# A change to a kernel

A Trainium2 kernel in Tile for eight cores. Each change is traced through the code before it is run; then its result is given, and at the end why.

## The inputs

From the reference program:

~~~python
kernel_name = 'mk_adaln_d1_jaxref_r8_d33931'
~~~

The reference program's inputs, by name, type and shape, before any split over the cores:

~~~text
L0_attn_x: bfloat16 [2, 1024, 256]
L0_attn_weight_qkv: bfloat16 [3072, 256]
L0_attn_weight_proj: bfloat16 [256, 2048]
L0_ffn_SU_ug: bfloat16 [256]
L0_ffn_SU_dp: bfloat16 [1024]
L0_ffn_Wscale_ug: bfloat16 [2048]
L0_ffn_Wscale_dp: bfloat16 [256]
L0_ffn_W_up: bfloat16 [1024, 256]
L0_ffn_W_gate: bfloat16 [1024, 256]
L0_ffn_W_down: bfloat16 [256, 1024]
L0_c: bfloat16 [2, 256]
L0_wmod: bfloat16 [256, 1536]
~~~

## The kernel

This version passes the check below.

~~~python
import contextlib
import numpy as np
import ml_dtypes
import concourse.bass as bass
from concourse import mybir
BF = mybir.dt.bfloat16
F32 = mybir.dt.float32
ALU = mybir.AluOpType
ACTF = mybir.ActivationFunctionType
G8 = [list(range(8))]
SCALE = 1.0 / float(np.sqrt(128.0))
def input_shard_spec():
    all8 = ("core_a", "core_b", "hbm")
    grp = ("core_b", "hbm")
    return {
        "L0_attn_x": ("core_a", None, None),
        "L0_c": ("core_a", None),
        "L0_attn_weight_qkv": (grp, None),
        "L0_attn_weight_proj": (None, grp),
        "L0_ffn_W_up": (all8, None),
        "L0_ffn_W_gate": (all8, None),
        "L0_ffn_W_down": (all8, None),
    }
def _hadamard(n):
    h = np.ones((1, 1), np.float32)
    while h.shape[0] < n:
        h = np.block([[h, h], [h, -h]])
    return h
def _consts():
    had = _hadamard(128)
    k = np.arange(128)
    mask = np.where(k[None, :] >= k[:, None], 3.0e38, 0.0).astype(np.float32)
    sel = np.zeros((128, 4, 128), np.float32)
    for r in range(8):
        for p in range(16):
            for blk in range(4):
                sel[r * 16 + p, blk, (r // 4) * 64 + blk * 16 + p] = 1.0
    return np.concatenate([mask, had, -had, sel.reshape(128, 512)], axis=1).astype(ml_dtypes.bfloat16)
def kernel(tc, ins, outs):
    nc = tc.nc
    out = outs[0]
    iddram = nc.inline_tensor(np.eye(128, dtype=np.float32).astype(ml_dtypes.bfloat16), name="kident")
    cdram = nc.inline_tensor(_consts(), name="kconsts")
    with contextlib.ExitStack() as es:
        cp = es.enter_context(tc.tile_pool(name="const", bufs=1))
        wk = es.enter_context(tc.tile_pool(name="work", bufs=2))
        wo = es.enter_context(tc.tile_pool(name="wo", bufs=3))
        pp = es.enter_context(tc.tile_pool(name="pp", bufs=6))
        psS = es.enter_context(tc.psum_pool(name="psS", bufs=2))
        psO = es.enter_context(tc.psum_pool(name="psO", bufs=4))
        psM = es.enter_context(tc.psum_pool(name="psM", bufs=2))
        es.enter_context(tc.manual_schedule())
        def mps(name="m", dt=F32, w=512):
            return psM.tile([128, w], dt, name=name, tag="m")
        def sps(name="s", dt=F32, w=512):
            return psS.tile([128, w], dt, name=name, tag="s")
        def ops(name="o", dt=F32, w=258):
            return psO.tile([128, w], dt, name=name, tag="o")
        xt = cp.tile([128, 8, 256], BF, name="xt")
        xr = ins["L0_attn_x"][0].rearrange("(t p) f -> p t f", p=128)
        cc2 = cp.tile([128, 2], BF, name="cc2")
        ident = cp.tile([128, 128], BF, name="ident")
        wm = cp.tile([128, 2, 1536], BF, name="wm")
        wmr = ins["L0_wmod"].rearrange("(t p) f -> p t f", p=128)
        wq = cp.tile([128, 6, 256], BF, name="wq")
        kc = cp.tile([128, 896], BF, name="kc")
        mask = kc[:, 0:128]
        had = kc[:, 128:256]
        nhad = kc[:, 256:384]
        sel = kc[:, 384:896].rearrange("p (b t) -> p b t", b=4)
        rows = cp.tile([14, 128], BF, name="rows")
        wug = cp.tile([128, 2, 256], BF, name="wug")
        wdn = cp.tile([32, 1024], BF, name="wdn")
        wp = cp.tile([128, 2, 512], BF, name="wp")
        nc.sync.dma_start(out=xt[:, 0:2, :], in_=xr[:, 0:2, :])
        nc.sync.dma_start(out=cc2[:], in_=ins["L0_c"][0].rearrange("(t p) -> p t", p=128))
        nc.sync.dma_start(out=xt[:, 2:4, :], in_=xr[:, 2:4, :])
        nc.sync.dma_start(out=ident[:], in_=iddram[:, :])
        nc.sync.dma_start(out=wq[:], in_=ins["L0_attn_weight_qkv"].rearrange("(t p) f -> p t f", p=128))
        nc.sync.dma_start(out=wm[:, :, 0:512], in_=wmr[:, :, 0:512])
        nc.sync.dma_start(out=xt[:, 4:8, :], in_=xr[:, 4:8, :])
        nc.sync.dma_start(out=kc[:], in_=cdram[:, :])
        nc.sync.dma_start(out=wm[:, :, 512:1536], in_=wmr[:, :, 512:1536])
        nc.sync.dma_start(out=rows[0:8, :], in_=ins["L0_ffn_SU_dp"].rearrange("(t f) -> t f", f=128))
        nc.sync.dma_start(out=rows[8:10, :], in_=ins["L0_ffn_SU_ug"].rearrange("(t f) -> t f", f=128))
        nc.sync.dma_start(out=rows[10:12, :], in_=ins["L0_ffn_Wscale_dp"].rearrange("(t f) -> t f", f=128))
        pid = nc.sync.partition_id()
        ws = ins["L0_ffn_Wscale_ug"].rearrange("(u t f) -> u t f", u=2, f=128)
        nc.sync.dma_start(out=rows[12:14, :], in_=ws[:, bass.ds(pid, 1), :].rearrange("u t f -> (u t) f"))
        nc.sync.dma_start(out=wp[:], in_=ins["L0_attn_weight_proj"].rearrange("(t p) f -> p t f", p=128))
        nc.sync.dma_start(out=wug[:, 0, :], in_=ins["L0_ffn_W_up"][:, :])
        nc.sync.dma_start(out=wug[:, 1, :], in_=ins["L0_ffn_W_gate"][:, :])
        nc.sync.dma_start(out=wdn[:], in_=ins["L0_ffn_W_down"][:, :])
        wrm = cp.tile([128, 512], BF, name="wrm")
        nc.vector.memset(wrm[:], 0.0)
        tl = cp.tile([128, 1], F32, name="tl")
        nc.scalar.activation(tl[:], wrm[:, 0:1], ACTF.Tanh)
        vS = cp.tile([128, 8, 130], BF, name="vS")
        nc.vector.memset(vS[:, :, 128:130], 1.0)
        wps = mps("warm")
        def warm(n, w=512):
            for _ in range(n):
                nc.tensor.matmul(wps[:, 0:w], lhsT=wrm[:, 0:128], rhs=wrm[:, 0:w], start=True, stop=True)
        warm(9)
        stats = cp.tile([128, 8, 6], F32, name="stats")
        mv = cp.tile([128, 8, 2], F32, name="mv")
        rstd = cp.tile([128, 8], F32, name="rstd")
        ve = cp.tile([128, 8], F32, name="ve")
        nhalf = cp.tile([128, 8], F32, name="nhalf")
        nc.gpsimd.memset(nhalf[:], -0.5)
        nmr = cp.tile([128, 8], F32, name="nmr")
        xn = cp.tile([128, 8, 256], BF, name="xn")
        hT = cp.tile([128, 2, 1024], BF, name="hT")
        qT = cp.tile([128, 8, 4, 128], BF, name="qT")
        kT = cp.tile([128, 1024], BF, name="kT")
        wqT = cp.tile([128, 2, 768], BF, name="wqT")
        modT = cp.tile([128, 12], F32, name="modT")
        g1a = cp.tile([128, 2], F32, name="g1a")
        def ln_stats(j, n=2):
            for t in range(2 * j, 2 * j + n):
                nc.vector.bn_stats(stats[:, t, :], xt[:, t, :])
            for t in range(2 * j, 2 * j + n):
                nc.vector.bn_aggr(mv[:, t, :], stats[:, t, :])
            s = slice(2 * j, 2 * j + n)
            nc.vector.tensor_scalar(ve[:, s], mv[:, s, 1], 1e-5, None, ALU.add)
            nc.gpsimd.tensor_tensor(rstd[:, s], ve[:, s], nhalf[:, s], ALU.pow)
        def norm_dve(t):
            nc.vector.tensor_scalar(xn[:, t, :], xt[:, t, :], mv[:, t, 0:1], rstd[:, t:t + 1], ALU.subtract, ALU.mult)
        def norm_act(t):
            nc.vector.scalar_tensor_tensor(nmr[:, t:t + 1], mv[:, t, 0:1], -1.0, rstd[:, t:t + 1], ALU.mult, ALU.mult)
            nc.scalar.activation(xn[:, t, :], xt[:, t, :], ACTF.Identity, scale=rstd[:, t:t + 1], bias=nmr[:, t:t + 1])
        def ln_transpose(j):
            p0 = ops("xT", BF, 256)
            p1 = ops("xT", BF, 256)
            for u in range(2):
                for f, ps in ((0, p0), (1, p1)):
                    nc.tensor.transpose(ps[:, u * 128:u * 128 + 128], xn[:, 2 * j + u, f * 128:f * 128 + 128], ident[:])
            nc.scalar.activation(hT[:, 0, j * 256:j * 256 + 256], p0[:], ACTF.Identity, scale=g1a[:, 0:1], bias=modT[:, 0:1])
            nc.vector.tensor_scalar(hT[:, 1, j * 256:j * 256 + 256], p1[:], g1a[:, 1:2], modT[:, 1:2], ALU.mult, ALU.add)
        def k_half(hf):
            tok = slice(hf * 512, hf * 512 + 512)
            ps = ops("k", F32, 512)
            for t in range(2):
                nc.tensor.matmul(ps[:], lhsT=wqT[:, t, 512:640], rhs=hT[:, t, tok], start=(t == 0), stop=(t == 1))
            nc.scalar.copy(kT[:, tok], ps[:])
        def q_half(hf, h):
            tok = slice(hf * 512, hf * 512 + 512)
            ps = ops("q", F32, 512)
            for t in range(2):
                nc.tensor.matmul(ps[:], lhsT=wqT[:, t, h * 128:h * 128 + 128], rhs=hT[:, t, tok], start=(t == 0), stop=(t == 1))
            dst = qT[:, 4 * hf:4 * hf + 4, h, :]
            src = ps[:].rearrange("p (b q) -> p b q", b=4)
            if hf == 0 or h != 3:
                nc.scalar.copy(dst, src)
            else:
                nc.vector.tensor_copy(dst, src)
        def v_half(hf):
            ps = ops("v", F32, 512)
            for m in range(4):
                for t in range(2):
                    nc.tensor.matmul(ps[:, m * 128:m * 128 + 128], lhsT=hT[:, t, hf * 512 + m * 128:hf * 512 + m * 128 + 128], rhs=wqT[:, t, 640:768], start=(t == 0), stop=(t == 1))
            nc.vector.tensor_copy(vS[:, 4 * hf:4 * hf + 4, 0:128], ps[:].rearrange("p (m d) -> p m d", m=4))
        ln_stats(0)
        ch = cp.tile([128, 2], F32, name="ch")
        nc.vector.tensor_scalar(ch[:], cc2[:], 0.5, None, ALU.mult)
        th = cp.tile([128, 2], F32, name="th")
        nc.scalar.activation(th[:], cc2[:], ACTF.Tanh, scale=0.5)
        scT = cp.tile([128, 2], BF, name="scT")
        nc.vector.scalar_tensor_tensor(scT[:], th[:], 1.0, ch[:], ALU.add, ALU.mult)
        ps = mps("mod1")
        ln_stats(1)
        pws = []
        for t in range(2):
            pw = sps("wt", BF, 768)
            for m in range(6):
                nc.tensor.transpose(pw[:, m * 128:m * 128 + 128], wq[:, m, t * 128:t * 128 + 128], ident[:])
            pws.append(pw)
        norm_act(1)
        norm_dve(0)
        nc.scalar.copy(wqT[:, 0, :], pws[0][:])
        nc.vector.tensor_copy(wqT[:, 1, :], pws[1][:])
        for o in range(4):
            for t in range(2):
                nc.tensor.matmul(ps[:, o:o + 1], lhsT=wm[:, t, o * 128:o * 128 + 128], rhs=scT[:, t:t + 1], start=(t == 0), stop=(t == 1))
        nc.vector.tensor_scalar(g1a[:], ps[:, 2:4], 1.0, None, ALU.add)
        nc.vector.tensor_copy(modT[:, 0:4], ps[:, 0:4])
        norm_dve(2)
        norm_dve(3)
        ln_transpose(0)
        warm(1)
        ln_transpose(1)
        warm(1)
        ln_stats(2)
        ln_stats(3)
        for t in range(4, 8):
            norm_dve(t)
        k_half(0)
        q_half(0, 0)
        q_half(0, 1)
        q_half(0, 2)
        q_half(0, 3)
        v_half(0)
        vec = cp.tile([128, 14], F32, name="vec")
        def t_vec():
            ps = mps("vt", BF, 16)
            nc.tensor.transpose(ps[:, 0:14], rows[:], ident[0:14, 0:14])
            nc.vector.tensor_copy(vec[:], ps[:, 0:14])
        def clamp_gate(dst, src, tmp):
            nc.gpsimd.tensor_scalar(tmp, src, 0.0, 2.0, ALU.is_ge, ALU.mult)
            nc.gpsimd.tensor_scalar(tmp, tmp, -1.0, None, ALU.add)
            nc.gpsimd.tensor_tensor(dst, src, tmp, ALU.mult)
            nc.gpsimd.tensor_scalar(dst, dst, 0.25, None, ALU.max)
            nc.gpsimd.tensor_tensor(dst, dst, tmp, ALU.mult)
        def diag(dst, col):
            nc.gpsimd.tensor_tensor(dst, ident[:], col.broadcast_to([128, 128]), ALU.mult)
        gate = cp.tile([128, 12], F32, name="gate")
        gtmp = cp.tile([128, 12], F32, name="gtmp")
        dga = cp.tile([128, 2, 128], BF, name="dga")
        pay = cp.tile([128, 784], BF, name="pay")
        nc.vector.memset(pay[:, 780:784], 0.0)
        def t_mod():
            ps = mps("mod2")
            for o in range(4, 12):
                for t in range(2):
                    nc.tensor.matmul(ps[:, o:o + 1], lhsT=wm[:, t, o * 128:o * 128 + 128], rhs=scT[:, t:t + 1], start=(t == 0), stop=(t == 1))
            nc.vector.tensor_copy(modT[:, 4:12], ps[:, 4:12])
            clamp_gate(gate[:, 4:12], modT[:, 4:12], gtmp[:, 4:12])
            for t in range(2):
                diag(dga[:, t, :], gate[:, 4 + t:5 + t])
        def t_payx():
            gw = wk.tile([128, 6], F32, name="gw")
            nc.gpsimd.tensor_scalar(gw[:, 0:2], modT[:, 8:10], 1.0, None, ALU.add)
            nc.gpsimd.tensor_copy(gw[:, 2:4], modT[:, 6:8])
            nc.gpsimd.tensor_tensor(gw[:, 4:6], gate[:, 10:12], vec[:, 10:12], ALU.mult)
            nc.gpsimd.tensor_copy(pay[:, 768:774], gw[:])
            nc.gpsimd.tensor_tensor(pay[:, 774:780], gw[:], pay[:, 768:774], ALU.subtract)
        wpT = cp.tile([128, 4, 256], BF, name="wpT")
        def t_wp(pr):
            ps = mps("wpt")
            for h in range(2):
                for t in range(2):
                    nc.tensor.matmul(ps[:, h * 256 + t * 128:h * 256 + t * 128 + 128], lhsT=wp[:, t, (2 * pr + h) * 128:(2 * pr + h) * 128 + 128], rhs=dga[:, t, :], start=True, stop=True)
            nc.scalar.copy(wpT[:, 2 * pr:2 * pr + 2, :], ps[:].rearrange("p (h f) -> p h f", h=2))
        dg = cp.tile([128, 2, 128], BF, name="dg")
        wt1 = cp.tile([128, 2, 256], BF, name="wt1")
        wd1 = cp.tile([128, 256], BF, name="wd1")
        bt = [cp.tile([128, 8, 32], F32, name="bt%d" % s) for s in range(4)]
        wall = cp.tile([128, 8, 784], BF, name="wall")
        def t_dg():
            for u in range(2):
                diag(dg[:, u, :], vec[:, 12 + u:13 + u])
        def t_wt1():
            ps = mps("wt1p")
            for t in range(2):
                for u in range(2):
                    nc.tensor.matmul(ps[:, t * 256 + u * 128:t * 256 + u * 128 + 128], lhsT=wug[:, u, t * 128:t * 128 + 128], rhs=dg[:, u, :], start=True, stop=True)
            nc.scalar.copy(wt1[:], ps[:].rearrange("p (t f) -> p t f", t=2))
        def t_wdt():
            ps = mps("wdt", BF, 256)
            for b in range(8):
                nc.tensor.transpose(ps[:, b * 32:b * 32 + 32], wdn[:, b * 128:b * 128 + 128], ident[0:32, 0:32])
            nc.vector.tensor_copy(wd1[:], ps[:])
        def t_wh():
            ps = mps("wh")
            for a in range(2):
                for t in range(2):
                    nc.tensor.matmul(ps[:, a * 256:a * 256 + 256], lhsT=(nhad if a == 1 and t == 1 else had), rhs=wt1[:, t, :], start=(t == 0), stop=(t == 1))
            for a in range(2):
                nc.vector.tensor_scalar(pay[:, a * 256:a * 256 + 256], ps[:, a * 256:a * 256 + 256], vec[:, 8 + a:9 + a], 1.0 / 16.0, ALU.mult, ALU.mult)
        def t_wdh():
            ps = mps("wdh", F32, 256)
            nc.tensor.matmul(ps[:], lhsT=had, rhs=wd1[:], start=True, stop=True)
            nc.vector.tensor_scalar(bt[0][:].rearrange("p b o -> p (b o)"), ps[:], 1.0 / 32.0, None, ALU.mult)
            for s in range(3):
                src = bt[s][:].rearrange("p (a c d) o -> p c a (d o)", c=2, d=1 << s)
                dst = bt[s + 1][:].rearrange("p (a c d) o -> p c a (d o)", c=2, d=1 << s)
                nc.gpsimd.tensor_tensor(dst[:, 0], src[:, 0], src[:, 1], ALU.add)
                nc.gpsimd.tensor_tensor(dst[:, 1], src[:, 0], src[:, 1], ALU.subtract)
            nc.gpsimd.tensor_tensor(pay[:, 512:768].rearrange("p (b o) -> p b o", b=8), bt[3][:], vec[:, 0:8].unsqueeze(2).broadcast_to([128, 8, 32]), ALU.mult)
        def exch(dst, src, **pat):
            with tc.collective(replica_groups=G8, shared_outs=[dst], sems=1) as cc:
                (recv,) = cc.sems
                inc = cc.remote_dma_broadcast_einops(dst, src, remote_sem=recv, **pat)
                cc.wait_inc(recv, inc, acquire=[dst])
        def t_wgather():
            exch(wall[:], pay[:], repeat="R p f -> S p R f")
        GB = cp.tile([128, 256], F32, name="GB")
        gcol = cp.tile([128, 2, 4, 64], BF, name="gcol")
        mx = cp.tile([128, 2, 4], F32, name="mx")
        def t_gcol():
            nc.vector.tensor_tensor(mx[:], wall[:, 0:8:4, 768:772], wall[:, 0:8:4, 774:778], ALU.add)
            for b in range(2):
                for hl in range(2):
                    nc.gpsimd.tensor_copy(gcol[:, b, 2 * hl:2 * hl + 2], wall[:, 4 * b, 772 + 6 * hl:774 + 6 * hl].unsqueeze(2).broadcast_to([128, 2, 64]))
        def t_GB():
            ps = mps("gb", F32, 256)
            for b in range(2):
                for t in range(2):
                    for hl in range(2):
                        nc.tensor.matmul(ps[64 * b:64 * b + 64, t * 128:t * 128 + 128], lhsT=gcol[:, b, 2 * hl + t, :], rhs=ident[:], start=(hl == 0), stop=(hl == 1))
            nc.scalar.copy(GB[:], ps[:])
        rl = cp.tile([128, 8, 4], F32, name="rl")
        part = [cp.tile([128, 4, 256], BF, name="part%d" % c) for c in range(2)]
        rec = [cp.tile([128, 1024], BF, name="rec%d" % c) for c in range(2)]
        order = [3, 0, 1, 4, 2, 5, 6, 7]
        units = []
        for i in order:
            ks = list(range(i))
            ks.insert((i + 1) // 2, i)
            for n, k in enumerate(ks):
                units.append((i, k, n == 0, n == len(ks) - 1))
        P = {}
        O = {}
        def emit_qk(u):
            i, k, first, last = units[u]
            s = sps()
            nc.tensor.matmul(s[:], lhsT=kT[:, k * 128:k * 128 + 128], rhs=qT[:, i].rearrange("p h q -> p (h q)"), start=True, stop=True)
            p = pp.tile([128, 4, 128], BF, name="p", tag="p")
            nc.scalar.activation(p[:].rearrange("p h q -> p (h q)"), s[:], ACTF.Exp, scale=SCALE)
            if k == i:
                nc.vector.tensor_tensor(p[:], p[:], mask.unsqueeze(1).broadcast_to([128, 4, 128]), ALU.min)
            P[u] = p
        def emit_pv(u):
            i, k, first, last = units[u]
            if first:
                O[i] = [ops(), ops()]
            p = P.pop(u)
            for h in range(4):
                o = O[i][h // 2]
                nc.tensor.matmul(o[:, (h % 2) * 129:(h % 2) * 129 + 129], lhsT=p[:, h, :], rhs=vS[:, k, 0:129], start=(first and h % 2 == 0), stop=(last and h % 2 == 1), skip_group_check=True)
            if last:
                on = wo.tile([128, 4, 128], BF, name="on", tag="on")
                for j in range(2):
                    ov = O[i][j][:].rearrange("p (h d) -> p h d", h=2)
                    nc.vector.reciprocal(rl[:, i, 2 * j:2 * j + 2], ov[:, :, 128])
                    nc.vector.tensor_tensor(on[:, 2 * j:2 * j + 2, :], ov[:, :, 0:128], rl[:, i, 2 * j:2 * j + 2].unsqueeze(2).broadcast_to([128, 2, 128]), ALU.mult)
                return on
        def emit_tr(i, on):
            pt = mps("oT", BF)
            for h in range(4):
                nc.tensor.transpose(pt[:, h * 128:h * 128 + 128], on[:, h, :], ident[:])
            ot = wk.tile([128, 4, 128], BF, name="ot", tag="ot")
            nc.vector.tensor_copy(ot[:].rearrange("p h q -> p (h q)"), pt[:])
            return ot
        def emit_proj(i, ot):
            pj = mps("pj", F32, 256)
            for h in range(4):
                nc.tensor.matmul(pj[:], lhsT=ot[:, h, :], rhs=wpT[:, h, :], start=(h == 0), stop=(h == 3))
            nc.vector.scalar_tensor_tensor(part[i // 4][:, i % 4, :], xt[:, i, :], 0.25, pj[:], ALU.mult, ALU.add)
        def finish_last(i, on):
            ots = []
            for j in range(2):
                pt = mps("oT", BF, 256)
                for h in range(2):
                    nc.tensor.transpose(pt[:, h * 128:h * 128 + 128], on[:, 2 * j + h, :], ident[:])
                ot = wk.tile([128, 2, 128], BF, name="otl", tag="otl")
                (nc.scalar.copy if j == 0 else nc.vector.tensor_copy)(ot[:].rearrange("p h q -> p (h q)"), pt[:])
                ots.append(ot)
            pj = ops("pj", F32, 256)
            for h in range(4):
                nc.tensor.matmul(pj[:], lhsT=ots[h // 2][:, h % 2, :], rhs=wpT[:, h, :], start=(h == 0), stop=(h == 3))
            nc.vector.scalar_tensor_tensor(part[i // 4][:, i % 4, :], xt[:, i, :], 0.25, pj[:], ALU.mult, ALU.add)
        class Ffn:
            def __init__(self, c):
                self.c = c
            def sel(self):
                px = mps("x1", F32, 256)
                rv = rec[self.c][:].rearrange("p (b f) -> p b f", b=4)
                for b in range(4):
                    nc.tensor.matmul(px[:], lhsT=sel[:, b, :], rhs=rv[:, b, :], start=(b == 0), stop=(b == 3))
                st = wk.tile([128, 6], F32, name="st", tag="st")
                m2 = wk.tile([128, 4], F32, name="m2", tag="m2")
                nc.vector.bn_stats(st[:], px[:])
                nc.vector.bn_aggr(m2[:, 0:2], st[:])
                nc.vector.tensor_scalar(m2[:, 3:4], m2[:, 1:2], 1e-5, None, ALU.add)
                nc.gpsimd.tensor_tensor(m2[:, 2:3], m2[:, 3:4], nhalf[:, 0:1], ALU.pow)
                self.px = px
                self.xn2 = wk.tile([128, 256], BF, name="xn2", tag="xn2")
                nc.vector.tensor_scalar(self.xn2[:], px[:], m2[:, 0:1], m2[:, 2:3], ALU.subtract, ALU.mult)
            def tr(self):
                pts = [mps("x2T", BF, 128), ops("x2T", BF, 128)]
                for t in range(2):
                    nc.tensor.transpose(pts[t][:], self.xn2[:, t * 128:t * 128 + 128], ident[:])
                self.h2 = wk.tile([128, 2, 128], BF, name="h2", tag="h2")
                for t in range(2):
                    for b in range(2):
                        wx = mx[:, b, :]
                        src = pts[t][:, b * 64:b * 64 + 64]
                        dst = self.h2[:, t, b * 64:b * 64 + 64]
                        if t == 0:
                            nc.scalar.activation(dst, src, ACTF.Identity, scale=wx[:, t:t + 1], bias=wx[:, 2 + t:3 + t])
                        else:
                            nc.vector.tensor_scalar(dst, src, wx[:, t:t + 1], wx[:, 2 + t:3 + t], ALU.mult, ALU.add)
                self.x1 = wk.tile([128, 256], F32, name="x1", tag="x1")
                nc.scalar.copy(self.x1[:], self.px[:])
                self.gT = wk.tile([128, 8, 128], BF, name="gT", tag="gT")
            def _ug(self, dst, n, off):
                for r in range(2):
                    for t in range(2):
                        nc.tensor.matmul(dst[:, r * 128:r * 128 + 128], lhsT=wall[:, 2 * n + r, t * 256 + off:t * 256 + off + 128], rhs=self.h2[:, t, :], start=(t == 0), stop=(t == 1))
            def gate(self, n):
                pg = sps("pg", F32, 256)
                self._ug(pg, n, 128)
                self.sg = wo.tile([128, 256], F32, name="sg", tag="sg")
                nc.scalar.activation(self.sg[:], pg[:], ACTF.Silu)
            def up(self, n):
                pu = ops("pu", F32, 256)
                self._ug(pu, n, 0)
                nc.vector.tensor_tensor(self.gT[:, 2 * n:2 * n + 2, :].rearrange("p r q -> p (r q)"), self.sg[:], pu[:], ALU.mult)
            def down(self, n):
                if n == 0:
                    self.py = ops("py", F32, 256)
                py = self.py
                for k in (2 * n, 2 * n + 1):
                    nc.tensor.matmul(py[:].rearrange("p (r o) -> p r o", r=8), lhsT=self.gT[:, k, :], rhs=wall[:, :, 512 + k * 32:544 + k * 32], start=(k == 0), stop=(k == 7))
            def fin(self):
                    py = self.py
                    y1 = wk.tile([128, 256], F32, name="y1", tag="y1")
                    nc.vector.tensor_tensor(y1[:], py[:], GB[:], ALU.mult)
                    self.yo = wk.tile([128, 256], BF, name="yo", tag="yo")
                    nc.vector.tensor_tensor(self.yo[:], y1[:], self.x1[:], ALU.add)
            def gather(self):
                c = self.c
                ev = cp.tile([128, 8, 256], BF, name="ev%d" % c)
                exch(ev[:], self.yo[:], repeat="R p f -> S p R f")
                for b in range(2):
                    dst = out[b, c * 512:c * 512 + 512, :].rearrange("(q r) f -> q r f", r=8)
                    nc.sync.dma_start(out=dst, in_=ev[b * 64:b * 64 + 64])
        fa, fb = Ffn(0), Ffn(1)
        nu = len(units)
        todo = {u: [] for u in range(nu + 12)}
        def at(u, f):
            todo[u].append(f)
        at(0, lambda: ln_transpose(2))
        at(0, lambda: ln_transpose(3))
        at(1, lambda: k_half(1))
        at(1, lambda: q_half(1, 0))
        at(1, t_vec)
        at(1, t_mod)
        at(1, t_dg)
        at(2, lambda: q_half(1, 1))
        at(2, lambda: q_half(1, 2))
        at(3, lambda: q_half(1, 3))
        at(3, lambda: v_half(1))
        at(4, t_wdt)
        at(5, lambda: t_wp(0))
        at(6, lambda: t_wp(1))
        at(7, t_wdh)
        at(9, t_wt1)
        at(10, t_payx)
        at(11, t_wh)
        at(13, t_wgather)
        at(27, t_gcol)
        at(27, fa.sel)
        at(30, t_GB)
        at(31, fa.tr)
        emit_qk(0)
        emit_qk(1)
        for u in range(nu):
            if u + 2 < nu:
                emit_qk(u + 2)
            on = emit_pv(u)
            if on is not None:
                i = units[u][0]
                cell = {}
                def f_tr(i=i, on=on, cell=cell):
                    cell["ot"] = emit_tr(i, on)
                def f_pj(i=i, cell=cell):
                    emit_proj(i, cell["ot"])
                if u < nu - 1:
                    at(u + 3, f_tr)
                    at(u + 6, f_pj)
                    if i == 2:
                        at(u + 6, lambda: exch(rec[0][:], part[0][:].rearrange("p b f -> p (b f)"), rearrange="R (p S) f -> S (R p) f"))
                else:
                    last = (lambda: finish_last(i, on),)
            for f in todo[u]:
                f()
        for u in range(nu, nu + 12):
            for f in todo[u]:
                f()
        nc.scalar.activation(tl[:], wrm[:, 0:1], ACTF.Silu)
        nc.scalar.activation(tl[:], wrm[:, 0:1], ACTF.Silu)
        fa.gate(0)
        last[0]()
        fa.up(0)
        exch(rec[1][:], part[1][:].rearrange("p b f -> p (b f)"), rearrange="R (p S) f -> S (R p) f")
        fa.gate(1)
        fa.up(1)
        fa.gate(2)
        fa.up(2)
        fa.gate(3)
        fa.up(3)
        fa.down(0)
        fa.down(1)
        fb.sel()
        fa.down(2)
        fa.down(3)
        for _ in range(4):
            nc.tensor.matmul(fa.px[:], lhsT=wrm[:, 0:128], rhs=wrm[:, 0:256], start=True, stop=True)
        fb.tr()
        fa.fin()
        fa.gather()
        for n in range(4):
            fb.gate(n)
            fb.up(n)
        for n in range(4):
            fb.down(n)
        fb.fin()
        fb.gather()
~~~

## The check

Each version is built for the chip and then run in the instruction-level simulator with its race detector on. The run must end, and the outputs must be finite and agree with the reference within bounds. A version can fail by a data race, a semaphore race, a deadlock, NaN or inf, wrong values, a read of memory that it has not written, or a refusal by the build. The simulator fills memory that was never written with NaN and refuses most reads of bytes that still belong to an earlier tile. Tile gives a tile its slot at its first write; tiles of one tag take their slots in the order in which the code first writes them, while other ready work may be reordered; a deadlock over slots is found when the kernel is built.

## Change 1, to the kernel above

~~~diff
--- before.py
+++ after.py
@@ -45,11 +45,13 @@
         cp = es.enter_context(tc.tile_pool(name="const", bufs=1))
         wk = es.enter_context(tc.tile_pool(name="work", bufs=2))
         wo = es.enter_context(tc.tile_pool(name="wo", bufs=3))
+        ep = es.enter_context(tc.tile_pool(name="ep", bufs=1))
         pp = es.enter_context(tc.tile_pool(name="pp", bufs=6))
         psS = es.enter_context(tc.psum_pool(name="psS", bufs=2))
         psO = es.enter_context(tc.psum_pool(name="psO", bufs=4))
         psM = es.enter_context(tc.psum_pool(name="psM", bufs=2))
-        es.enter_context(tc.manual_schedule())
+        ms = contextlib.ExitStack()
+        ms.enter_context(tc.manual_schedule())
         def mps(name="m", dt=F32, w=512):
             return psM.tile([128, w], dt, name=name, tag="m")
         def sps(name="s", dt=F32, w=512):
@@ -360,6 +362,23 @@
             for h in range(4):
                 nc.tensor.matmul(pj[:], lhsT=ots[h // 2][:, h % 2, :], rhs=wpT[:, h, :], start=(h == 0), stop=(h == 3))
             nc.vector.scalar_tensor_tensor(part[i // 4][:, i % 4, :], xt[:, i, :], 0.25, pj[:], ALU.mult, ALU.add)
+        okc = cp.tile([128, 8, 4], F32, name="okc")
+        oks = cp.tile([128, 1], F32, name="oks")
+        okb = cp.tile([128, 1], BF, name="okb")
+        onec = cp.tile([128, 128], BF, name="onec")
+        nc.gpsimd.memset(onec[:], 1.0)
+        def check_sums():
+            nc.vector.tensor_scalar(okc[:], rl[:], 1e-20, None, ALU.is_ge)
+            nc.vector.scalar_tensor_tensor(okc[:], rl[:], 1e20, okc[:], ALU.is_le, ALU.mult)
+            nc.vector.reduce_sum(oks[:], okc[:].rearrange("p b h -> p (b h)"), axis=mybir.AxisListType.X)
+            nc.vector.tensor_copy(okb[:], oks[:])
+        badf = cp.tile([128, 1], BF, name="badf")
+        def count_bad():
+            pc = ops("cnt", F32, 2)
+            nc.tensor.matmul(pc[:, 0:1], lhsT=onec[:], rhs=okb[:], start=True, stop=True)
+            nc.vector.tensor_scalar(badf[:], pc[:, 0:1], 4095.5, None, ALU.is_lt)
+        def put_flag(yo):
+            nc.gpsimd.tensor_copy(yo[:, 256:258], badf[:].broadcast_to([128, 2]))
         class Ffn:
             def __init__(self, c):
                 self.c = c
@@ -417,15 +436,17 @@
                     py = self.py
                     y1 = wk.tile([128, 256], F32, name="y1", tag="y1")
                     nc.vector.tensor_tensor(y1[:], py[:], GB[:], ALU.mult)
-                    self.yo = wk.tile([128, 256], BF, name="yo", tag="yo")
-                    nc.vector.tensor_tensor(self.yo[:], y1[:], self.x1[:], ALU.add)
-            def gather(self):
+                    self.yo = wk.tile([128, 258], BF, name="yo", tag="yo")
+                    nc.vector.tensor_tensor(self.yo[:, 0:256], y1[:], self.x1[:], ALU.add)
+            def gather(self, flag=False):
                 c = self.c
-                ev = cp.tile([128, 8, 256], BF, name="ev%d" % c)
-                exch(ev[:], self.yo[:], repeat="R p f -> S p R f")
+                w = 258 if flag else 256
+                ev = ep.tile([128, 8, w], BF, name="ev%d" % c, tag="ev%d" % c)
+                exch(ev[:], self.yo[:, 0:w], repeat="R p f -> S p R f")
                 for b in range(2):
                     dst = out[b, c * 512:c * 512 + 512, :].rearrange("(q r) f -> q r f", r=8)
-                    nc.sync.dma_start(out=dst, in_=ev[b * 64:b * 64 + 64])
+                    nc.sync.dma_start(out=dst, in_=ev[b * 64:b * 64 + 64, :, 0:256])
+                return ev
         fa, fb = Ffn(0), Ffn(1)
         nu = len(units)
         todo = {u: [] for u in range(nu + 12)}
@@ -487,12 +508,14 @@
         exch(rec[1][:], part[1][:].rearrange("p b f -> p (b f)"), rearrange="R (p S) f -> S (R p) f")
         fa.gate(1)
         fa.up(1)
+        check_sums()
         fa.gate(2)
         fa.up(2)
         fa.gate(3)
         fa.up(3)
         fa.down(0)
         fa.down(1)
+        count_bad()
         fb.sel()
         fa.down(2)
         fa.down(3)
@@ -500,7 +523,14 @@
             nc.tensor.matmul(fa.px[:], lhsT=wrm[:, 0:128], rhs=wrm[:, 0:256], start=True, stop=True)
         fb.tr()
         fa.fin()
-        fa.gather()
+        put_flag(fa.yo)
+        ev = fa.gather(flag=True)
+        flag = cp.tile([1, 8], mybir.dt.int32, name="flag")
+        fsum = cp.tile([1, 8], F32, name="fsum")
+        nc.gpsimd.tensor_copy(fsum[:], ev[0:1, :, 256])
+        for w in (4, 2, 1):
+            nc.gpsimd.tensor_tensor(fsum[:, 0:w], fsum[:, 0:w], fsum[:, w:2 * w], ALU.add)
+        nc.gpsimd.tensor_copy(flag[:], fsum[:])
         for n in range(4):
             fb.gate(n)
             fb.up(n)
@@ -508,3 +538,51 @@
             fb.down(n)
         fb.fin()
         fb.gather()
+        ms.close()
+        sl = es.enter_context(tc.tile_pool(name="slow", bufs=2))
+        rv = nc.values_load(flag[0:1, 0:1], min_val=0, max_val=8)
+        with tc.If(rv > 0, preferred_fallthrough_block=False):
+            mk = sl.tile([128, 128], F32, name="mk", tag="mk")
+            pm = mps("mk", BF, 128)
+            nc.tensor.transpose(pm[:], mask, ident[:])
+            nc.vector.tensor_scalar(mk[:], pm[:], 1.5e38, 2.0, ALU.subtract, ALU.mult)
+            for i in range(8):
+                n = i + 1
+                on = wo.tile([128, 4, 128], BF, name="on", tag="on")
+                for h in range(4):
+                    sc = sl.tile([128, 1024], F32, name="sc", tag="sc")
+                    for k0 in range(0, n, 4):
+                        w = min(4, n - k0) * 128
+                        ps = sps("ss")
+                        nc.tensor.matmul(ps[:, 0:w], lhsT=qT[:, i, h, :], rhs=kT[:, k0 * 128:k0 * 128 + w], start=True, stop=True)
+                        nc.scalar.copy(sc[:, k0 * 128:k0 * 128 + w], ps[:, 0:w])
+                    nc.vector.tensor_tensor(sc[:, i * 128:n * 128], sc[:, i * 128:n * 128], mk[:], ALU.min)
+                    rm = sl.tile([128, 2], F32, name="rm", tag="rm")
+                    nc.vector.reduce_max(rm[:, 0:1], sc[:, 0:n * 128], axis=mybir.AxisListType.X)
+                    nc.vector.tensor_scalar(rm[:, 1:2], rm[:, 0:1], -SCALE, None, ALU.mult)
+                    pe = sl.tile([128, 1024], BF, name="pe", tag="pe")
+                    nc.scalar.activation(pe[:, 0:n * 128], sc[:, 0:n * 128], ACTF.Exp, scale=SCALE, bias=rm[:, 1:2])
+                    pt = sps("pt", BF, 1024)
+                    for k in range(n):
+                        nc.tensor.transpose(pt[:, k * 128:k * 128 + 128], pe[:, k * 128:k * 128 + 128], ident[:])
+                    pq = sl.tile([128, 1024], BF, name="pq", tag="pq")
+                    nc.vector.tensor_copy(pq[:, 0:n * 128], pt[:, 0:n * 128])
+                    o = ops("os", F32, 129)
+                    for k in range(n):
+                        nc.tensor.matmul(o[:], lhsT=pq[:, k * 128:k * 128 + 128], rhs=vS[:, k, 0:129], start=(k == 0), stop=(k == n - 1))
+                    rs = sl.tile([128, 1], F32, name="rs", tag="rs")
+                    nc.vector.reciprocal(rs[:], o[:, 128:129])
+                    nc.vector.tensor_scalar(on[:, h, :], o[:, 0:128], rs[:], None, ALU.mult)
+                emit_proj(i, emit_tr(i, on))
+            for c in range(2):
+                exch(rec[c][:], part[c][:].rearrange("p b f -> p (b f)"), rearrange="R (p S) f -> S (R p) f")
+            for f in (Ffn(0), Ffn(1)):
+                f.sel()
+                f.tr()
+                for n in range(4):
+                    f.gate(n)
+                    f.up(n)
+                for n in range(4):
+                    f.down(n)
+                f.fin()
+                f.gather()
~~~

### Trace

1. Hunks in order.
 - Pools: `ep` (SBUF, bufs=1) is added; `manual_schedule` moves into its own stack `ms`.
 - Helpers: `okc`, `oks`, `okb`, `onec`, `badf` in `cp`; `check_sums`, `count_bad` (tag "o", pool psO), `put_flag`.
 - `fin`/`gather`: `yo` grows to 258 columns; `ev` moves from `cp` to `ep` under tag `ev0`/`ev1`, 258 wide with the flag; the output DMA reads `0:256`; `ev` is returned.
 - Calls: `check_sums()` after `fa.up(1)`, `count_bad()` after `fa.down(1)`, `put_flag` and `gather(flag=True)`, then `fsum` and `flag` on gpsimd.
 - Tail: `ms.close()`, pool `sl`, `values_load`, and a `tc.If` with a slow attention, two `rec` exchanges, two FFNs and two gathers.

2. Pools and scope. `ms` is closed by hand after `fb.gather()`; the pools stay open in `es`, which outlives the If. `last` is a lambda over the outer `i` and `on`. The tail rebinds both, but `last[0]()` runs before that, after `fa.gate(0)`. The added loop `for w in (4, 2, 1)` touches no captured name. Closed.

3. `check_sums`. It reads `rl[:]`, all 32 columns. Writers: `nc.vector.reciprocal(rl[:, i, 2 * j:2 * j + 2], ...)` for each `i` in `order` (3,0,1,4,2,5,6,7, all eight) and j=0,1. The last unit's reciprocals are emitted in `emit_pv(nu-1)`, before the tail. So every column is written. `okc` is first written by the `is_ge` op and then read and rewritten in place with the same access pattern. `reduce_sum` of 32 ones gives 32 in F32 `oks`; bf16 holds 32 exactly. All are SBUF operands starting at partition 0, so the two-input quadrant hazard does not arise. The Trainium skill warns that a same-engine read after a write needs a semaphore; Tile generates those from the tile accesses.

4. `count_bad`. `lhsT=onec` is [128,128] of ones, memset on gpsimd; `rhs=okb` is [128,1]. The output is [128,1] with value 128*32 = 4096. `4096 < 4095.5` is false, so `badf` is 0. Only column 0 of `pc` is written and only column 0 is read. `pc` has its own bank, since two live tiles never share one, so `start=True` cannot clear the bits of `py`, which is open between `down(1)` and `down(2)`.

5. Does one more "o" tile deadlock psO (4 slots)? The order is pu0, pj or pj/pu0 as emitted, then pu1, pu2, pu3, py, cnt, x2T of fb, and fb's pu0. `last[0]()` precedes `fa.up(0)`, so pj precedes pu0. Each pu and pj is released by a vector op emitted before `down(0)`. py lives until `fa.fin()`. cnt is released by the `badf` op, which waits only for its matmul. x2T is released by `fb.tr`. fb's pu1 would at worst want py's slot, and `fa.fin()` comes before `fb.gate(0)`. Each wait points to earlier code. Closed.

6. `yo`. Columns 0:256 are written by `nc.vector.tensor_tensor(self.yo[:, 0:256], ...)`; 256:258 by `put_flag`, called for `fa` before `fa.gather(flag=True)`. For `fb`, `flag=False` gives w=256 and columns 256:258 are never read. In the If, the new `Ffn` objects also use w=256. No unwritten column is sent. `broadcast_to([128, 2])` on a [128,1] source is legal for gpsimd, SBUF to SBUF.

7. Exchange shape. Source [128,258], destination [128,8,258], pattern `"R p f -> S p R f"`: counts match, 8*258 per partition. A row is 516 bytes, a multiple of 4 but not of 16 or 32. `pay` carries padding from 780 to 784 columns, which raises the question whether the remote DMA wants aligned rows. The DMA rules require element alignment, which holds; the Trainium skill states no larger multiple for a plain copy. The code that lowers `remote_dma_broadcast_einops` is not printed, so a small risk remains.

8. Output DMA. `ev[b*64:b*64+64, :, 0:256]` is [64,8,256], and `dst` is `(q r) f -> q r f` with q=64, r=8, f=256. Shapes agree; partitions step only in dim 0.

9. Flag. `ev[0:1, :, 256]` is [1,8], one value per sender R, all written by the exchange, acquired by `acquire=[dst]`. The adds fold 4, 2, 1: `fsum[:,0:4]+[4:8]`, then 2, then 1. They use partition 0 alone, so one Q7 core does them. `flag` gets all eight columns as int32; `flag[0:1,0:1]` is loaded, 0 within [0, 8]. Every core gathers the same eight values, so all cores branch alike; a split branch around collectives would hang, and it cannot arise here.

10. Does the gpsimd wait on `ev` block something needed? Gpsimd work before it (the pow of `fb.sel`, `put_flag`) is already emitted, and each core's own send in `fa.gather` precedes it. `fb` after it has no gpsimd compute; a send issued there would only be delayed. No cycle.

11. Slow branch, for the build. `pm` BF 128 fits one bank; `pt` BF 1024 is 2048 bytes, exactly one bank; `ss` is F32 512, exactly one. `mk`: bf16 3e38 less 1.5e38, times 2, is about 3e38, below the fp32 maximum; the other entries are -3e38. For i=0, n=1: one score matmul of w=128. For i=4, n=5: k0=0 gives 512 and k0=4 gives 128. For i=7: 512 twice. Transposes write n*128 columns and the copy reads the same. Vector reads at most one PSUM tensor per op.

12. Slots in the branch, now scheduled freely. psS takes ss, (ss), pt per head; each is released by a copy into `sc` or `pq` whose inputs come from earlier tiles of that tag. `sc`, `pe`, `pq` have 2 slots and their consumers come later in the same head. In `sel`/`tr`, px and x2T fill two psM slots, both released in `tr`. No cycle.

13. `ep` reuse. The second `ev0` is 256 wide, sharing the slot of the 258-wide one, with bufs=1. Would a peer overwrite `ev0` while the first output DMA reads it? The exchange names `shared_outs=[dst]`, and peers wait for a collective's ready signals; the local slot needs the release of the first tile. This is also inside a branch not taken when the flag is 0. Whether the builder accepts a collective inside `tc.If` is not shown in the printed lines; its semaphores appear through `cc.sems` and `wait_inc`.

14. Space. The growth is `sl`: sc 8 KiB, pe and pq 4 KiB each, mk 1 KiB. The constants and work tiles sum to roughly 110 KiB, far below about 208 KiB.

15. Weighing. No fault is certain. The flag is 0 unless a softmax sum leaves [1e-20, 1e20], where the earlier version would be near overflow, so the fast outputs stand as before. The riskiest new access is the 258-column exchange and its read `ev[0:1, :, 256]`, closed by `put_flag(fa.yo)` before `fa.gather(flag=True)` and by `acquire=[dst]`. The residual risks are a refusal or semaphore trouble for collectives under the If. The forecast is a pass.

Verdict before the run: it passes the check (chance of passing: 73 in 100).

### Result

The version passed the check.

## Why change 1 passed

A near version deadlocked:

~~~text
concourse.bass_interp.DeadlockException: Deadlock detected!
Tile x1_1025 (needed by I-1026, InstMatmult from kernel.py::389) is waiting for a slot of tag 'm' of pool 'psM' (bufs=2); all of that tag's slots are held by cnt_1023, x1_828.
If the tiles on a line above must be live at the same time, raise bufs= for their tag or give some of them another tag.
Core 0, ins I-1027, InstMatmult from kernel.py::389 deadlocked waiting for instruction I-1026, InstMatmult from kernel.py::389 to start in instruction I-1027
Core 0, ins I-1028, InstMatmult from kernel.py::389 deadlocked waiting for instruction I-1027, InstMatmult from kernel.py::389 to start in instruction I-1028
[cut]
~~~

From that version to this one:

~~~diff
--- before.py
+++ after.py
@@ -368,5 +368,4 @@
         onec = cp.tile([128, 128], BF, name="onec")
         nc.gpsimd.memset(onec[:], 1.0)
-        cell2 = {}
         def check_sums():
             nc.vector.tensor_scalar(okc[:], rl[:], 1e-20, None, ALU.is_ge)
@@ -374,10 +373,11 @@
             nc.vector.reduce_sum(oks[:], okc[:].rearrange("p b h -> p (b h)"), axis=mybir.AxisListType.X)
             nc.vector.tensor_copy(okb[:], oks[:])
+        badf = cp.tile([128, 1], BF, name="badf")
         def count_bad():
-            cell2["ps"] = mps("cnt", F32, 2)
-            nc.tensor.matmul(cell2["ps"][:, 0:1], lhsT=onec[:], rhs=okb[:], start=True, stop=True)
+            pc = ops("cnt", F32, 2)
+            nc.tensor.matmul(pc[:, 0:1], lhsT=onec[:], rhs=okb[:], start=True, stop=True)
+            nc.vector.tensor_scalar(badf[:], pc[:, 0:1], 4095.5, None, ALU.is_lt)
         def put_flag(yo):
-            nc.vector.tensor_scalar(yo[:, 256:257], cell2["ps"][:, 0:1], 4095.5, None, ALU.is_lt)
-            nc.vector.tensor_copy(yo[:, 257:258], yo[:, 256:257])
+            nc.gpsimd.tensor_copy(yo[:, 256:258], badf[:].broadcast_to([128, 2]))
         class Ffn:
             def __init__(self, c):
~~~

The weak place is `psM`, with two slots under tag "m". `fa.px` keeps one across `fb.sel()`, because the four filler matmuls into `fa.px` are written after it. `fb.sel()` needs the other for its `px`. The kernel before the change had that slot free.

The near version took the count from `mps("cnt", F32, 2)` and read it only in `put_flag`, after `fa.fin()`. The message gives the waiter as x1_1025 and the holders as cnt_1023 and x1_828. Only `sel` names a tile of tag "m" x1, and `count_bad()` stands just before `fb.sel()`, so these are the `px` of `fb.sel()`, the count and `fa.px`. Releasing cnt needs `put_flag`, which writes two columns of `yo` on the vector queue behind the ops of `fa.fin()`. `fa.fin()` needs `fa.down(2)` and `fa.down(3)`, whose matmuls follow those of `fb.sel()` on the tensor queue. `fa.px` is freed only after the fillers, also later. So the wait closes on itself.

Here `pc = ops("cnt", F32, 2)` uses `psO`, and the `is_lt` op into `badf` drains it inside `count_bad`. The later `put_flag` reads SBUF only, so the count holds no "m" slot. In `psO` the pj and pu tiles are drained by vector ops already written, so four slots suffice beside py. The rule, that a tile keeps its slot until its last accessor, comes from the message and Tile's slot rules.

On a chip. No chip run of this version is shown, and a pass in the simulator leaves that open.

The trace in hindsight. The forecast was right. Step 5 decided it: cnt sits in psO, "is released by the `badf` op", and pj, the pu tiles and py leave it a slot. Step 4's bank argument also holds.

Step 15 says the guard trips "where the earlier version would be near overflow". False: the code trips at sums of about 1e20 and 1e-20; fp32 overflows at about 3.4e38, and the low side is no overflow at all.

Steps 7 and 13 rested on unprinted builder code. The pass settles the 516-byte row for build and simulator, and shows that collectives inside `tc.If` build; announced counts work inside arms. If the flag was 0 as step 4 computes, the arm's arithmetic and the second use of `ev0` were not run.

To carry over. When a change adds a PSUM tile to a rotating tag, list the tiles of that tag still live at the next first write; if they hold all of its slots, drain the new one to SBUF before that later tile must be written, give one of them another tag, or raise `bufs=`.
